# A change to a kernel

A Trainium2 kernel in Tile for eight cores. Each change is traced through the code before it is run; then its result is given, and at the end why.

## The inputs

From the reference program:

~~~python
kernel_name = 'mk_adaln_d1_jaxref_r8_efa4a6'
~~~

The reference program's inputs, by name, type and shape, before any split over the cores:

~~~text
L0_attn_x: bfloat16 [2, 1024, 256]
L0_attn_g_norm: bfloat16 [256]
L0_attn_Wq: bfloat16 [256, 2048]
L0_attn_Wkv: bfloat16 [256, 256]
L0_attn_Wout: bfloat16 [2048, 256]
L0_attn_g_out: bfloat16 [256]
L0_ffn_router_w: bfloat16 [8, 256]
L0_ffn_w1: bfloat16 [8, 352, 256]
L0_ffn_w2: bfloat16 [8, 256, 176]
L0_c: bfloat16 [2, 256]
L0_wmod: bfloat16 [256, 1536]
~~~

## The kernel

This version passes the check below.

~~~python
import concourse.tile as tile
import concourse.bass as bass
from concourse import mybir
from concourse.masks import make_identity
BF = mybir.dt.bfloat16
F16 = mybir.dt.float16
F32 = mybir.dt.float32
U32 = mybir.dt.uint32
AF = mybir.ActivationFunctionType
OP = mybir.AluOpType
AX = mybir.AxisListType
ET = mybir.EngineType
_ALL = ("core_a", "core_b", "hbm")
GROUPS = [list(range(8))]
def input_shard_spec():
    return {
        "L0_attn_x": (None, _ALL, None),
        "L0_ffn_w1": (_ALL, None, None),
        "L0_ffn_w2": (_ALL, None, None),
    }
def kernel(tc, ins, outs):
    nc = tc.nc
    from contextlib import ExitStack
    with ExitStack() as ctx:
        sb = ctx.enter_context(tc.sbuf_pool(name="sb", bufs=1))
        wk = ctx.enter_context(tc.sbuf_pool(name="wk", bufs=2))
        dram = ctx.enter_context(tc.tile_pool(name="dram", bufs=1, space=bass.MemoryType.DRAM))
        psS = ctx.enter_context(tc.psum_pool(name="psS", bufs=3))
        psO = ctx.enter_context(tc.psum_pool(name="psO", bufs=2))
        psM = ctx.enter_context(tc.psum_pool(name="psM", bufs=3))
        modd = dram.tile([4, 2, 256], F32, name="modd")
        every = [sb.tile([128, 8, 258], F16, name=f"every{b}") for b in range(2)]
        W1 = sb.tile([128, 4, 1408], BF, name="W1")
        W2d = dram.tile([8, 2, 88, 256], BF, name="W2d")
        fall = [sb.tile([128, 8, 258], BF, name="fall0")]
        fhalf = [sb.tile([64, 8, 256], BF, name=f"fhalf{i}") for i in range(2)]
        fslow = [sb.tile([128, 8, 256], BF, name=f"fslow{b}") for b in range(2)]
        cc = ctx.enter_context(tc.collective(
            replica_groups=GROUPS, sems=9,
            shared_outs=[every[0][:], every[1][:], W1[:], W2d[:], fall[0][:], *(t[:] for t in fhalf), fslow[0][:], fslow[1][:]]))
        _body(tc, nc, ins, outs[0], sb, wk, psS, psO, psM, every, W1, W2d, modd, fall, fhalf, fslow, cc)
def _body(tc, nc, ins, out, sb, wk, psS, psO, psM, every, W1, W2d, modd, fall, fhalf, fslow, cc):
    from contextlib import ExitStack
    order = ExitStack()
    order.enter_context(tc.manual_schedule(engines={ET.PE, ET.Activation, ET.DVE, ET.Pool, ET.SP}))
    x_d, wmod_d, c_d = ins["L0_attn_x"], ins["L0_wmod"], ins["L0_c"]
    V, S, G, PE = nc.vector, nc.scalar, nc.gpsimd, nc.tensor
    def pm(shape, dt=F32, name="pm"):
        return psM.tile(shape, dt, tag="pm", name=name)
    def pS(shape, dt=F32, name="s"):
        return psS.tile(shape, dt, tag="s", name=name)
    def pO(shape, dt=F32, name="o"):
        return psO.tile(shape, dt, tag="o", name=name)
    x = sb.tile([128, 2, 256], BF, name="x")
    cT = sb.tile([128, 2, 2], BF, name="cT")
    nc.sync.dma_start(out=x[:, 0, :], in_=x_d[0])
    nc.sync.dma_start(out=cT[:], in_=c_d.rearrange("b (k p) -> p b k", p=128))
    wm0 = sb.tile([128, 2, 512], BF, name="wm0")
    wmr = wmod_d.rearrange("(k p) n -> p k n", p=128)
    nc.sync.dma_start(out=wm0[:, :, 256:512], in_=wmr[:, :, 256:512])
    nc.sync.dma_start(out=wm0[:, :, 0:256], in_=wmr[:, :, 0:256])
    nc.sync.dma_start(out=x[:, 1, :], in_=x_d[1])
    gn = sb.tile([128, 2], BF, name="gn")
    nc.sync.dma_start(out=gn[:], in_=ins["L0_attn_g_norm"].rearrange("(k p) -> p k", p=128))
    wkv = sb.tile([128, 2, 256], BF, name="wkv")
    nc.sync.dma_start(out=wkv[:], in_=ins["L0_attn_Wkv"].rearrange("(k p) n -> p k n", p=128))
    wq = sb.tile([128, 2, 2048], BF, name="wq")
    wqr = ins["L0_attn_Wq"].rearrange("(k p) n -> p k n", p=128)
    for cols in (slice(0, 512), slice(512, 1024), slice(1024, 2048)):
        nc.sync.dma_start(out=wq[:, :, cols], in_=wqr[:, :, cols])
    w1o = sb.tile([88, 4, 256], BF, name="w1o")
    nc.sync.dma_start(out=w1o[:], in_=ins["L0_ffn_w1"][0].rearrange("(t p) c -> p t c", p=88))
    w2o = sb.tile([128, 2, 176], BF, name="w2o")
    nc.sync.dma_start(out=w2o[:], in_=ins["L0_ffn_w2"][0].rearrange("(t p) c -> p t c", p=128))
    rw8 = sb.tile([8, 256], BF, name="rw8")
    nc.sync.dma_start(out=rw8[:], in_=ins["L0_ffn_router_w"][:, :])
    go = sb.tile([128, 2], BF, name="go")
    nc.sync.dma_start(out=go[:], in_=ins["L0_attn_g_out"].rearrange("(k p) -> p k", p=128))
    dz = sb.tile([128, 512], BF, name="dz")
    V.memset(dz[:], 0.0)
    mhalf = sb.tile([128, 4], F32, name="mhalf")
    V.memset(mhalf[:], -0.5)
    send = [sb.tile([128, 258], F16, name=f"send{b}") for b in range(2)]
    for b in range(2):
        V.memset(send[b][:, 256:258], 1.0)
    cen = sb.tile([128, 2, 256], F16, name="cen")
    V.memset(cen[:], -1.0 / 256)
    warm = sb.tile([128, 1], F32, name="warm")
    S.activation(out=warm[:], in_=dz[:, 0:1], func=AF.Tanh)
    idb = sb.tile([128, 128], BF, name="idb")
    make_identity(nc, idb[:])
    idh = sb.tile([128, 128], F16, name="idh")
    V.tensor_copy(idh[:], idb[:])
    iota8 = sb.tile([128, 8], F32, name="iota8")
    G.iota(iota8[:], [[1, 8]], base=0, channel_multiplier=0, allow_small_or_imprecise_dtypes=True)
    ones = sb.tile([128, 1], BF, name="ones")
    V.memset(ones[:], 1.0)
    dps = pS([128, 512], name="dummy")
    def dummies(n, w=512):
        for _ in range(n):
            PE.matmul(dps[:, 0:w], dz[:, 0:128], dz[:, 0:w], start=True, stop=True)
    dummies(6)
    def stats(src, name):
        st = sb.tile([128, 6], F32, name="st_" + name)
        V.bn_stats(st[:], src)
        mv = sb.tile([128, 2], F32, name="mv_" + name)
        V.bn_aggr(mv[:], st[:])
        return mv
    def rsq(out_ap, src, eps):
        n = src.shape[-1]
        e = wk.tile([128, n], F32, name="rsq_e", bufs=6)
        V.tensor_scalar(e[:], src, eps, None, OP.add)
        G.tensor_tensor(out_ap, e[:], mhalf[:, 0:n], OP.pow)
    r1 = [sb.tile([128, 1], F32, name=f"r1_{b}") for b in range(2)]
    def x_stats(b):
        st = sb.tile([128, 6], F32, name=f"st_h1_{b}")
        V.bn_stats(st[:], x[:, b, :])
        return st
    def x_aggr(b, st):
        mv = sb.tile([128, 2], F32, name=f"mv_h1_{b}")
        V.bn_aggr(mv[:], st[:])
        rsq(r1[b][:], mv[:, 1:2], 1e-5)
        return mv
    th = sb.tile([128, 2, 2], F32, name="th")
    S.activation(out=th[:], in_=cT[:], func=AF.Tanh, scale=0.5)
    chc = sb.tile([128, 2, 2], F32, name="chc")
    G.tensor_scalar(chc[:], cT[:], 0.5, None, OP.mult)
    mv0 = x_aggr(0, x_stats(0))
    sc = sb.tile([128, 2, 2], F16, name="sc")
    V.scalar_tensor_tensor(sc[:], th[:], 1.0, chc[:], OP.add, OP.mult)
    for k in range(2):
        V.tensor_scalar(cen[:, k, k * 128:(k + 1) * 128], idb[:], -1.0 / 256, None, OP.add)
    mc = sb.tile([128, 2, 2, 2], F32, name="mc")
    for v in range(2):
        colp = pO([128, 2, 2], name="colp")
        for k in range(2):
            for kc in range(2):
                c0 = (256, 0)[v] + 128 * k
                PE.matmul(colp[:, k, :], wm0[:, kc, c0:c0 + 128], sc[:, :, kc], start=(k == 0 and kc == 0),
                          stop=(k == 1 and kc == 1), skip_group_check=True)
        mc_in = colp
        if v == 0:
            dummies(6, 128)
            V.tensor_scalar(mc[:, 0], mc_in[:], 1.0, None, OP.add)
        else:
            sa_in = mc_in
    xnT = [[sb.tile([128, 128], F16, name=f"xnT{b}{k}") for k in range(2)] for b in range(2)]
    hT0 = [[sb.tile([128, 128], F16, name=f"hT0{b}{k}") for k in range(2)] for b in range(2)]
    zf = [sb.tile([128, 256], F16, name=f"zf{b}") for b in range(2)]
    epsk = [sb.tile([128, 1], F32, name=f"epsk{b}") for b in range(2)]
    epsq = [sb.tile([128, 1], F32, name=f"epsq{b}") for b in range(2)]
    r2 = [sb.tile([128, 1], F32, name=f"r2_{b}") for b in range(2)]
    gnf = sb.tile([128, 2], F32, name="gnf")
    def z_op(b, mv):
        V.tensor_scalar(zf[b][:], x[:, b, :], mv[:, 0:1], r1[b][:], OP.subtract, OP.mult)
    def zT_mm(b, alloc):
        tp = [alloc([128, 128], F16, name="zT_ps") for _ in range(2)]
        for k in range(2):
            PE.transpose(tp[k][:], zf[b][:, k * 128:(k + 1) * 128], idh[:])
        return tp
    def hT_evac(b, tp):
        S.activation(out=hT0[b][0][:], in_=tp[0][:], func=AF.Identity, scale=mc[:, 0, 0, b:b + 1],
                     bias=mc[:, 1, 0, b:b + 1])
        V.tensor_scalar(hT0[b][1][:], tp[1][:], mc[:, 0, 1, b:b + 1], mc[:, 1, 1, b:b + 1], OP.mult, OP.add)
    def cen_mm(b):
        dp = [pm([128, 128], name="cen_ps") for _ in range(2)]
        for ko in range(2):
            for kc in range(2):
                PE.matmul(dp[ko][:], cen[:, kc, ko * 128:(ko + 1) * 128], hT0[b][kc][:],
                          start=(kc == 0), stop=(kc == 1))
        return dp
    def xnT_evac(b, dp):
        S.activation(out=xnT[b][0][:], in_=dp[0][:], func=AF.Copy, scale=gnf[:, 0:1])
        V.tensor_scalar(xnT[b][1][:], dp[1][:], gnf[:, 1:2], None, OP.mult)
    sv = [sb.tile([128, 2, 128], BF, name=f"sv{b}") for b in range(2)]
    def sv_op(b, dp):
        for k in range(2):
            S.activation(out=sv[b][:, k, :], in_=dp[k][:], func=AF.Square)
    def var_mm(b, alloc):
        vp = alloc([128, 1], name="var_ps")
        for k in range(2):
            PE.matmul(vp[:], sv[b][:, k, :], ones[:], start=(k == 0), stop=(k == 1))
        return vp
    def h_stats(b, vp):
        e = sb.tile([128, 1], F32, name=f"e_h2_{b}")
        V.tensor_scalar(e[:], vp[:], 1.0 / 256, 1e-5, OP.mult, OP.add)
        G.tensor_tensor(r2[b][:], e[:], mhalf[:, 0:1], OP.pow)
        V.tensor_scalar(epsk[b][:], e[:], 6.25e-14, None, OP.mult)
        V.tensor_scalar(epsq[b][:], e[:], 2.0 ** -12 * 1e-12, None, OP.mult)
    KV = [None, None]
    RK = [sb.tile([128, 1], F32, name=f"rk{b}") for b in range(2)]
    ssk = [sb.tile([128, 1], F32, name=f"ssk{b}") for b in range(2)]
    kn = [sb.tile([128, 128], F16, name=f"kn{b}") for b in range(2)]
    def kv_mm(b):
        KV[b] = pm([128, 256], name="kv_ps")
        for k in range(2):
            PE.matmul(KV[b][:], xnT[b][k][:], wkv[:, k, :], start=(k == 0), stop=(k == 1))
        sqk = sb.tile([128, 128], F32, name=f"sqk{b}")
        S.activation(out=sqk[:], in_=KV[b][:, 0:128], func=AF.Square, scale=0.25, accum_out=ssk[b][:])
    def v_op(b):
        V.tensor_scalar(send[b][:, 128:256], KV[b][:, 128:256], r2[b][:], None, OP.mult)
    ok = sb.tile([128, 48], F32, name="ok")
    def k_check(b):
        V.scalar_tensor_tensor(send[b][:, 257:258], ssk[b][:], RK[b][:], RK[b][:], OP.mult, OP.mult)
    def q_check(b, j, ss, r):
        c = ok[:, 16 * b + 4 * j:16 * b + 4 * j + 4]
        G.tensor_tensor(c, ss, r, OP.mult)
        G.tensor_tensor(c, c, r, OP.mult)
    def kn_op(b):
        V.tensor_scalar(kn[b][:], KV[b][:, 0:128], RK[b][:], None, OP.mult)
    def kT_op(b):
        kt = pm([128, 128], F16, name="kT_ps")
        PE.transpose(kt[:], kn[b][:], idh[:])
        V.tensor_copy(send[b][:, 0:128], kt[:])
    def head_send(b):
        cc.remote_dma_broadcast_einops(every[b][:], send[b][:], remote_sem=cc.sems[b], repeat="R p f -> S p R f")
        cc.wait_inc(cc.sems[b], 16, acquire=[every[b][:]])
    qT = [[sb.tile([128, 4, 128], F16, name=f"qT{b}{j}") for j in range(4)] for b in range(2)]
    def q_mm(b, j, alloc):
        qp = alloc([128, 4, 128], name="q_ps")
        for k in range(2):
            PE.matmul(qp[:], xnT[b][k][:], wq[:, k, j * 512:(j + 1) * 512], start=(k == 0), stop=(k == 1))
        return qp
    def q_rest(b, j, qp):
        sq = wk.tile([128, 4, 128], F32, name="sq")
        S.activation(out=sq[:], in_=qp[:], func=AF.Square, scale=0.25)
        yield
        yield
        ss = wk.tile([128, 4], F32, name="ss", bufs=4)
        V.tensor_reduce(ss[:], sq[:], axis=AX.X, op=OP.add)
        yield
        r = wk.tile([128, 4], F32, name="rq", bufs=4)
        rsq(r[:], ss[:], epsq[b][:])
        yield
        yield
        yield
        yield
        qn = wk.tile([128, 4, 128], F16, name="qn", bufs=3)
        V.tensor_tensor(qn[:], qp[:], r[:].unsqueeze(2).to_broadcast([128, 4, 128]), OP.mult)
        yield
        yield
        tp = pm([128, 4, 128], F16, name="qT_ps")
        for h in range(4):
            PE.transpose(tp[:, h, :], qn[:, h, :], idh[:])
        yield
        V.tensor_copy(qT[b][j][:], tp[:])
        q_check(b, j, ss[:], r[:])
        yield
    def q_chunk(b, j):
        qp = q_mm(b, j, pm)
        yield
        yield from q_rest(b, j, qp)
    def run(g, n=99):
        for _ in range(n):
            if next(g, 0) == 0:
                return
    z_op(0, mv0)
    tp0 = zT_mm(0, pm)
    dummies(4, 128)
    V.tensor_copy(mc[:, 1], sa_in[:])
    V.tensor_copy(gnf[:], gn[:])
    hT_evac(0, tp0)
    st1 = x_stats(1)
    dummies(1, 256)
    dp0 = cen_mm(0)
    xnT_evac(0, dp0)
    mv1 = x_aggr(1, st1)
    sv_op(0, dp0)
    kv_mm(0)
    vp0 = var_mm(0, pS)
    q0 = q_mm(0, 0, pO)
    h_stats(0, vp0)
    ss = sb.tile([128, 4], F32, name="ss0")
    sq = sb.tile([128, 4, 128], F32, name="sq0")
    rq = sb.tile([128, 4], F32, name="rq0")
    qn = sb.tile([128, 4, 128], F16, name="qn0")
    for h in range(4):
        S.activation(out=sq[:, h, :], in_=q0[:, h, :], func=AF.Square, scale=0.25, accum_out=ss[:, h:h + 1])
    rsq(RK[0][:], ssk[0][:], epsk[0][:])
    z_op(1, mv1)
    v_op(0)
    rsq(rq[:, 0:2], ss[:, 0:2], epsq[0][:])
    kn_op(0)
    k_check(0)
    tp1 = zT_mm(1, pS)
    rsq(rq[:, 2:4], ss[:, 2:4], epsq[0][:])
    kT_op(0)
    head_send(0)
    q1 = q_mm(0, 1, pO)
    wm1 = sb.tile([128, 2, 1024], BF, name="wm1")
    V.memset(wm1[0:1, 0, 0:1], 0.0)
    nc.sync.dma_start(out=wm1[:], in_=wmr[:, :, 512:1536])
    w1t = sb.tile([128, 2, 352], BF, name="w1t")
    w2t = sb.tile([88, 2, 256], BF, name="w2t")
    W2 = sb.tile([128, 11, 256], BF, name="W2")
    rwT = sb.tile([128, 2, 8], BF, name="rwT")
    p1 = pm([128, 2, 352], BF, name="w1_ps")
    for k in range(2):
        for t in range(4):
            PE.transpose(p1[:, k, t * 88:(t + 1) * 88], w1o[:, t, k * 128:(k + 1) * 128], idb[0:88, 0:88])
    def q0_norm(i):
        V.tensor_tensor(qn[:, 2 * i:2 * i + 2, :], q0[:, 2 * i:2 * i + 2, :],
                        rq[:, 2 * i:2 * i + 2].unsqueeze(2).to_broadcast([128, 2, 128]), OP.mult)
        qt0 = pm([128, 2, 128], F16, name="qT_ps")
        for h in range(2):
            PE.transpose(qt0[:, h, :], qn[:, 2 * i + h, :], idh[:])
        return qt0
    q1r = q_rest(0, 1, q1)
    run(q1r, 1)
    qt0 = q0_norm(0)
    hT_evac(1, tp1)
    V.tensor_copy(qT[0][0][:, 0:2, :], qt0[:])
    S.activation(out=w1t[:], in_=p1[:], func=AF.Copy)
    dp1 = cen_mm(1)
    xnT_evac(1, dp1)
    sv_op(1, dp1)
    qt0 = q0_norm(1)
    q_check(0, 0, ss[:], rq[:])
    V.tensor_copy(qT[0][0][:, 2:4, :], qt0[:])
    p2 = pm([88, 2, 256], BF, name="w2_ps")
    for t in range(2):
        for hh_ in range(2):
            PE.transpose(p2[:, t, hh_ * 128:(hh_ + 1) * 128], w2o[:, hh_, t * 88:(t + 1) * 88], idb[:])
    vp1 = var_mm(1, pS)
    kv_mm(1)
    S.activation(out=w2t[:], in_=p2[:], func=AF.Copy)
    h_stats(1, vp1)
    rt = pm([128, 2, 8], BF, name="rw_ps")
    for k in range(2):
        PE.transpose(rt[:, k, :], rw8[:, k * 128:(k + 1) * 128], idb[0:8, 0:8])
    S.activation(out=rwT[:], in_=rt[:], func=AF.Copy)
    run(q1r, 4)
    def head_b():
        rsq(RK[1][:], ssk[1][:], epsk[1][:])
        yield
        yield
        v_op(1)
        k_check(1)
        yield
        kn_op(1)
        yield
        yield
        yield
        kt = pm([128, 128], F16, name="kT_ps")
        PE.transpose(kt[:], kn[1][:], idh[:])
        yield
        yield
        V.tensor_copy(send[1][:, 0:128], kt[:])
        head_send(1)
        V.tensor_copy(wo[0:1, 0, 0:1], send[1][0:1, 0:1])
        nc.sync.dma_start(out=wo[:], in_=ins["L0_attn_Wout"].rearrange("(k p) n -> p k n", p=128))
        yield
    wo = sb.tile([128, 16, 256], BF, name="wo")
    W2g = sb.tile([128, 11, 256], F16, name="W2g")
    def w2_scale():
        for m in range(11):
            G.tensor_tensor(W2g[:, m, :], W2[:, m, :], GB[:, 1, :], OP.mult)
            yield
    MR = sb.tile([128, 4, 2, 256], F32, name="MR")
    G1, GB, SB, CB = (MR[:, v, :, :] for v in range(4))
    def mod_late():
        col = pm([128, 4, 2, 2], name="col")
        mms = [(v, k, kc) for v in range(4) for k in range(2) for kc in range(2)]
        for v, k, kc in mms:
            c0 = (0, 768, 256, 512)[v] + 128 * k
            PE.matmul(col[:, v, :, k], wm1[:, kc, c0:c0 + 128], sc[:, :, kc],
                      start=((v, k, kc) == mms[0]), stop=((v, k, kc) == mms[-1]), skip_group_check=True)
            if k == 1 and kc == 1 and v in (0, 1, 2):
                yield
        yield
        yield
        f = sb.tile([128, 4, 2, 2], F32, name="fs_f")
        u = sb.tile([128, 2, 2, 2], F32, name="fs_u")
        V.tensor_scalar(u[:], col[:, 0:2], -0.25, 0.25, OP.max, OP.min)
        s = sb.tile([128, 2, 2, 2], F32, name="fs_s")
        V.tensor_scalar(s[:], col[:, 0:2], 0.0, 0.5, OP.is_ge, OP.mult)
        V.tensor_tensor(u[:], col[:, 0:2], u[:], OP.subtract)
        V.tensor_copy(f[:, 2, :, :], col[:, 2, :, :])
        V.tensor_scalar(f[:, 3, :, :], col[:, 3, :, :], 1.0, None, OP.add)
        yield
        V.scalar_tensor_tensor(f[:, 0:2], s[:], -0.25, u[:], OP.add, OP.add)
        yield
        V.tensor_tensor(f[:, 0, :, :], f[:, 0, :, :], go[:].unsqueeze(1).to_broadcast([128, 2, 2]), OP.mult)
        yield
        hi = sb.tile([128, 16], F16, name="fs_hi")
        V.tensor_copy(hi[:], f[:].rearrange("p v b k -> p (v b k)"))
        yield
        lo = sb.tile([128, 16], F16, name="fs_lo")
        V.tensor_tensor(lo[:], f[:].rearrange("p v b k -> p (v b k)"), hi[:], OP.subtract)
        yield
        yield
        m = pm([16, 128], name="m1")
        PE.matmul(m[:], hi[:], idh[:], start=True, stop=False)
        PE.matmul(m[:], lo[:], idh[:], start=False, stop=True)
        yield
        rows = sb.tile([16, 128], F32, name="rows")
        V.tensor_copy(rows[:], m[:])
        nc.sync.dma_start(out=modd[:].rearrange("v b (k c) -> (v b k) c", k=2), in_=rows[:])
        nc.sync.dma_start(out=MR[:], in_=modd[:].unsqueeze(0).to_broadcast([128, 4, 2, 256]))
        yield
    def expert_send():
        cc.remote_dma_broadcast_einops(
            W1[:].rearrange("p a (r i) -> p a r i", r=8), w1t[:].rearrange("p k (a i) -> p (k a) i", a=2),
            remote_sem=cc.sems[2], repeat="R p a i -> S p a R i")
        yield
        cc.remote_dma_broadcast_einops(
            W2d[:], w2t[:], remote_sem=cc.sems[3], repeat="R p t h -> S R t p h")
        cc.wait_inc(cc.sems[2], 16, acquire=[W1[:]])
        yield
    def w2_load():
        cc.wait_inc(cc.sems[3], 16, acquire=[W2d[:]])
        nc.sync.dma_start(out=W2[:], in_=W2d[:].rearrange("r t p h -> (r t p) h").rearrange("(q m) h -> q m h", m=11))
        yield
    OT = [sb.tile([128, 16, 128], F16, name=f"OT{b}") for b in range(2)]
    Y = [None, None]
    def outproj(b, heads):
        for h in heads:
            PE.matmul(Y[b][:], OT[b][:, h, :], wo[:, h, :], start=(h == 0), stop=(h == 15))
    def group_norm(g, o, on):
        i = 2 * (g % 2)
        rl = wk.tile([128, 2, 1], F32, name="rl")
        V.reciprocal(rl[:], o[:, :, 128:129])
        V.tensor_tensor(on[:, i:i + 2, :], o[:, :, 0:128], rl[:].to_broadcast([128, 2, 128]), OP.mult)
    def group_post(b, g, o, on):
        yield
        group_norm(g, o, on)
        yield
        if g % 2 == 0 and not (b == 1 and g == 6):
            return
        hs_ = range(4) if g != 7 or b == 0 else range(2, 4)
        if b == 1 and g == 6:
            hs_ = range(2)
        yield
        if not (b == 1 and g >= 6):
            yield
        tp = pm([128, len(hs_), 128], F16, name="oT_ps")
        for a, h in enumerate(hs_):
            PE.transpose(tp[:, a, :], on[:, h, :], idh[:])
        yield
        h0 = 4 * (g // 2) + hs_[0]
        V.tensor_copy(OT[b][:, h0:h0 + len(hs_), :], tp[:])
        yield
    X1 = sb.tile([128, 2, 256], F32, name="X1")
    hT = [sb.tile([128, 2, 128], F16, name=f"hT{b}") for b in range(2)]
    wr = [sb.tile([128, 128], BF, name=f"wr{b}") for b in range(2)]
    W1v = W1[:].rearrange("p a (q m) -> p a m q", m=11)
    def post_ln(b):
        y = Y[b]
        mv = stats(y[:], f"o1_{b}")
        r = sb.tile([128, 1], F32, name=f"ro1_{b}")
        rsq(r[:], mv[:, 1:2], 1e-5)
        t = wk.tile([128, 256], F32, name="t_o")
        V.scalar_tensor_tensor(t[:], y[:], mv[:, 0:1], G1[:, b, :], OP.subtract, OP.mult)
        yield
        yield
        V.scalar_tensor_tensor(X1[:, b, :], t[:], r[:], x[:, b, :], OP.mult, OP.add)
        mv2 = stats(X1[:, b, :], f"o2_{b}")
        rr = sb.tile([128, 1], F32, name=f"ro2_{b}")
        rsq(rr[:], mv2[:, 1:2], 1e-5)
        t2 = wk.tile([128, 256], F32, name="t_o2")
        V.scalar_tensor_tensor(t2[:], X1[:, b, :], mv2[:, 0:1], CB[:, b, :], OP.subtract, OP.mult)
        yield
        yield
        h = wk.tile([128, 256], F16, name="h_o")
        V.scalar_tensor_tensor(h[:], t2[:], rr[:], SB[:, b, :], OP.mult, OP.add)
        yield
        yield
        yield
        tp = [pm([128, 128], F16, name=f"hT_ps{k}") for k in range(2)]
        for k in range(2):
            PE.transpose(tp[k][:], h[:, k * 128:(k + 1) * 128], idh[:])
        S.activation(out=hT[b][:, 0, :], in_=tp[0][:], func=AF.Copy)
        V.tensor_copy(hT[b][:, 1, :], tp[1][:])
        yield
        yield
    def router(b, scale=0.25):
        lp = pm([128, 8], name="lg_ps")
        for k in range(2):
            PE.matmul(lp[:], hT[b][:, k, :], rwT[:, k, :], start=(k == 0), stop=(k == 1))
        yield
        m8 = wk.tile([128, 8], F32, name="m8")
        i8 = wk.tile([128, 8], U32, name="i8")
        V.max_with_indices(m8[:], i8[:], lp[:])
        d = wk.tile([128, 1], F32, name="dlt")
        V.tensor_tensor(d[:], m8[:, 0:1], m8[:, 1:2], OP.subtract)
        e = wk.tile([128, 2, 8], F32, name="e12")
        V.tensor_tensor(e[:], iota8[:].unsqueeze(1).to_broadcast([128, 2, 8]),
                        i8[:, 0:2].unsqueeze(2).to_broadcast([128, 2, 8]), OP.is_equal)
        tt = wk.tile([128, 1], F32, name="tt")
        S.activation(out=tt[:], in_=d[:], func=AF.Tanh, scale=0.5)
        yield
        ed = wk.tile([128, 8], F32, name="ed")
        V.tensor_tensor(ed[:], e[:, 0, :], e[:, 1, :], OP.subtract)
        es = wk.tile([128, 8], F32, name="es")
        V.tensor_tensor(es[:], e[:, 0, :], e[:, 1, :], OP.add)
        yield
        wx = wk.tile([128, 8, 16], F16, name="wx")
        V.scalar_tensor_tensor(wx[:], ed[:].unsqueeze(2).to_broadcast([128, 8, 16]), tt[:],
                               es[:].unsqueeze(2).to_broadcast([128, 8, 16]), OP.mult, OP.add)
        yield
        yield
        wp = pm([128, 128], F16, name="wT_ps")
        PE.transpose(wp[:], wx[:].rearrange("p e i -> p (e i)"), idh[:])
        yield
        V.tensor_scalar(wr[b][:], wp[:], scale, None, OP.mult)
        ready.append(b)
        yield
    ready = []
    act = [sb.tile([128, 11, 128], BF, name=f"act{b}") for b in range(2)]
    def moe_a_mm(j0, c):
        gu = pm([128, 2, 2, 128], name="gu_ps")
        for a in range(2):
            for i in range(c):
                for k in range(2):
                    PE.matmul(gu[:, a, i, :], W1v[:, 2 * k + a, j0 + i], hT[0][:, k, :],
                              start=(k == 0 and i == 0 and a == 0), stop=(k == 1 and i == c - 1 and a == 1),
                              skip_group_check=True)
        return gu
    def moe_a_evac(c, gu):
        t = wk.tile([128, 2, 128], F32, name="ta", bufs=3)
        S.activation(out=t[:, 0:c, :], in_=gu[:, 0, 0:c, :], func=AF.Tanh, scale=0.5)
        ub = wk.tile([128, 2, 128], BF, name="uba", bufs=6)
        S.activation(out=ub[:, 0:c, :], in_=gu[:, 1, 0:c, :], func=AF.Copy)
        return t, ub
    def moe_a_gate(c, gu):
        s1 = wk.tile([128, 2, 128], BF, name="sa_", bufs=6)
        S.activation(out=s1[:, 0:c, :], in_=gu[:, 0, 0:c, :], func=AF.Silu)
        return s1
    def moe_a_up(c, gu):
        ub = wk.tile([128, 2, 128], BF, name="uba", bufs=6)
        S.activation(out=ub[:, 0:c, :], in_=gu[:, 1, 0:c, :], func=AF.Copy, scale=2.0)
        return ub
    def moe_a_silu(c, gu):
        return moe_a_gate(c, gu), moe_a_up(c, gu)
    def moe_a_s(c, gu, t):
        s1 = wk.tile([128, 2, 128], BF, name="sa_", bufs=6)
        V.scalar_tensor_tensor(s1[:, 0:c, :], t[:, 0:c, :], 1.0, gu[:, 0, 0:c, :], OP.add, OP.mult)
        return s1
    def w_bc(b, n):
        return wr[b][:].unsqueeze(1).to_broadcast([128, n, 128])
    def moe_a_act(j0, c, s1, ub):
        u1 = wk.tile([128, 2, 128], BF, name="ua_", bufs=3)
        G.tensor_tensor(u1[:, 0:c, :], ub[:, 0:c, :], w_bc(0, c), OP.mult)
        G.tensor_tensor(act[0][:, j0:j0 + c, :], s1[:, 0:c, :], u1[:, 0:c, :], OP.mult)
    half = []
    def moe_a_pairs(js):
        for j0 in js:
            gu = moe_a_mm(j0, 2)
            yield
            t, ub = moe_a_evac(2, gu)
            yield
            half.append((j0, 2, moe_a_s(2, gu, t), ub))
            yield
    def moe_a_products():
        for _ in range(3):
            while not (half and ready):
                yield
            moe_a_act(*half.pop(0))
            yield
    CH = [(0, 4), (4, 4), (8, 3)]
    def moe_half(b, a, m0, n, dst):
        for i in range(n):
            for k in range(2):
                PE.matmul(dst[:, i, :], W1v[:, 2 * k + a, m0 + i], hT[b][:, k, :],
                          start=(k == 0 and i == 0), stop=(k == 1 and i == n - 1), skip_group_check=True)
    def moe_silu(m0, n, alloc):
        gp = alloc([128, 4, 128], name="g_ps")
        moe_half(1, 0, m0, n, gp)
        s1 = wk.tile([128, 4, 128], BF, name="s1", bufs=3)
        S.activation(out=s1[:, 0:n, :], in_=gp[:, 0:n, :], func=AF.Silu)
        return s1
    def moe_g(b, m0, n, alloc):
        gp = alloc([128, 4, 128], name="g_ps")
        moe_half(b, 0, m0, n, gp)
        t = wk.tile([128, 4, 128], F32, name="mt", bufs=3)
        S.activation(out=t[:, 0:n, :], in_=gp[:, 0:n, :], func=AF.Tanh, scale=0.5)
        return gp, t
    def moe_u(b, m0, n, alloc):
        up = alloc([128, 4, 128], name="u_ps")
        moe_half(b, 1, m0, n, up)
        ub = wk.tile([128, 4, 128], BF, name="ub", bufs=3)
        S.activation(out=ub[:, 0:n, :], in_=up[:, 0:n, :], func=AF.Copy)
        return ub
    def moe_s(m0, n, gp, t):
        s1 = wk.tile([128, 4, 128], BF, name="s1", bufs=3)
        V.scalar_tensor_tensor(s1[:, 0:n, :], t[:, 0:n, :], 1.0, gp[:, 0:n, :], OP.add, OP.mult)
        return s1
    def moe_m(m0, n, s1, ub):
        m1 = wk.tile([128, 4, 128], BF, name="m1_", bufs=3)
        V.tensor_tensor(m1[:, 0:n, :], s1[:, 0:n, :], ub[:, 0:n, :], OP.mult)
        return m1
    def down_mm(b, y2, m0, n):
        w = W2g if b else W2
        for m in range(m0, m0 + n):
            PE.matmul(y2[:], act[b][:, m, :], w[:, m, :], start=(m == 0), stop=(m == 10))
    fins = [sb.tile([128, 258], BF, name="fin0")]
    def guard():
        for b in range(2):
            V.tensor_copy(ok[:, 32 + 8 * b:40 + 8 * b], every[b][:, :, 257])
            yield
        V.tensor_scalar(ok[:], ok[:], 4.0, None, OP.is_le)
        yield
        V.memset(fins[0][:, 257:258], 0.0)
        V.tensor_reduce(fins[0][:, 256:257], ok[:], axis=AX.X, op=OP.min)
        yield
    def fin_send(b, fin, dst, sem):
        cc.remote_dma_broadcast_einops(dst[:], fin[:], remote_sem=sem, repeat="R p f -> S p R f")
        cc.wait_inc(sem, 16, acquire=[dst[:]])
        nc.sync.dma_start(out=out[b].rearrange("(r p) c -> p r c", p=128), in_=dst[:, :, 0:256])
    def fin_op(b, y2):
        fh = sb.tile([128, 256], BF, name="finh")
        for i in range(2):
            rows = slice(64 * i, 64 * i + 64)
            V.tensor_tensor(fh[rows, :], y2[rows, :], X1[rows, b, :], OP.add)
            sem = cc.sems[5 if i == 0 else 8]
            cc.remote_dma_broadcast_einops(fhalf[i][:], fh[rows, :], remote_sem=sem, repeat="R p f -> S p R f")
            cc.wait_inc(sem, 16, acquire=[fhalf[i][:]])
        for i in range(2):
            nc.sync.dma_start(out=out[b].rearrange("(r i p) c -> i p r c", i=2, p=64)[i], in_=fhalf[i][:])
    steps = [(b, g, j) for b in range(2) for g in range(8) for j in range(4)]
    N = len(steps)
    P = [None] * N
    def qk(i):
        b, g, j = steps[i]
        s = pS([128, 2, 2, 128], name="s")
        for u in range(2):
            PE.matmul(s[:, u, :, :], every[b][:, 2 * j + u, 0:128], qT[b][g // 2][:, 2 * (g % 2):2 * (g % 2) + 2, :],
                      start=(u == 0), stop=(u == 1), skip_group_check=True)
        p = wk.tile([128, 2, 2, 128], BF, name="p", bufs=4)
        S.activation(out=p[:], in_=s[:], func=AF.Exp)
        P[i] = p
    def chain(*gs):
        for g in gs:
            yield from g
    def post_a():
        Y[0] = pm([128, 256], name="y_ps0")
        outproj(0, range(12))
        yield
        outproj(0, range(12, 16))
        yield
        yield from post_ln(0)
        active.append(router(0))
        active.append(chain(moe_a_pairs((0, 2, 4))))
        active.append(moe_a_products())
    starts = {
        0: [q1r, q_chunk(0, 2), head_b()],
        6: [q_chunk(0, 3)],
        13: [mod_late()],
        4: [expert_send()],
        18: [w2_load()],
        14: [q_chunk(1, 0)],
        20: [q_chunk(1, 1)],
        25: [q_chunk(1, 2)],
        30: [q_chunk(1, 3)],
        36: [post_a()],
        39: [w2_scale()],
        48: [guard()],
    }
    active = []
    qk(0)
    qk(1)
    o = None
    for i in range(N):
        b, g, j = steps[i]
        if i + 2 < N:
            qk(i + 2)
        if j == 0:
            o = pO([128, 2, 129], name="o")
        for u in range(2):
            for h in range(2):
                PE.matmul(o[:, h, :], P[i][:, u, h, :], every[b][:, 2 * j + u, 128:257],
                          start=(j == 0 and u == 0 and h == 0), stop=(j == 3 and u == 1 and h == 1),
                          skip_group_check=True)
        if j == 3:
            if g % 2 == 0:
                on = wk.tile([128, 4, 128], F16, name="on")
            active.insert(0, group_post(b, g, o, on))
        active += starts.get(i, [])
        for f in list(active):
            if next(f, 0) == 0:
                active.remove(f)
    dps2 = pS([128, 512], name="dummy2")
    def dummies2(n, w=512):
        for _ in range(n):
            PE.matmul(dps2[:, 0:w], dz[:, 0:128], dz[:, 0:w], start=True, stop=True)
    last, *others = active
    run(last, 2)
    Y[1] = pS([128, 256], name="y_ps1")
    outproj(1, range(10))
    run(last, 1)
    outproj(1, range(10, 14))
    run(last)
    outproj(1, range(14, 16))
    S.activation(out=warm[:], in_=dz[:, 0:1], func=AF.Silu)
    ln = post_ln(1)
    for f in others:
        run(f)
    gu5 = moe_a_mm(10, 1)
    gu3 = moe_a_mm(6, 2)
    gu4 = moe_a_mm(8, 2)
    s5, ub5 = moe_a_silu(1, gu5)
    ub3 = moe_a_up(2, gu3)
    ub4 = moe_a_up(2, gu4)
    s3 = moe_a_gate(2, gu3)
    s4 = moe_a_gate(2, gu4)
    run(ln, 1)
    ua5 = wk.tile([128, 128], BF, name="ua5")
    V.tensor_tensor(ua5[:], ub5[:, 0, :], wr[0][:], OP.mult)
    ua3 = wk.tile([128, 2, 128], BF, name="ua3")
    G.tensor_tensor(ua3[:], ub3[:], w_bc(0, 2), OP.mult)
    ua4 = wk.tile([128, 2, 128], BF, name="ua4")
    G.tensor_tensor(ua4[:], ub4[:], w_bc(0, 2), OP.mult)
    y2a = pO([128, 256], name="y2_ps")
    down_mm(0, y2a, 0, 6)
    dummies2(2)
    run(ln, 2)
    V.tensor_tensor(act[0][:, 10, :], s5[:, 0, :], ua5[:], OP.mult)
    V.tensor_tensor(act[0][:, 6:8, :], s3[:], ua3[:], OP.mult)
    dummies2(4)
    run(ln, 1)
    V.tensor_tensor(act[0][:, 8:10, :], s4[:], ua4[:], OP.mult)
    run(ln, 3)
    down_mm(0, y2a, 6, 5)
    run(ln)
    t_f = wk.tile([128, 256], F32, name="t_f")
    V.tensor_tensor(t_f[:], y2a[:], GB[:, 0, :], OP.mult)
    G.tensor_tensor(fins[0][:, 0:256], t_f[:], X1[:, 0, :], OP.add)
    fin_send(0, fins[0], fall[0], cc.sems[4])
    rt = router(1, 0.5)
    run(rt, 1)
    (a0, n0), (a1, n1), (a2, n2) = CH
    run(rt, 1)
    s0 = moe_silu(a0, n0, pS)
    run(rt, 3)
    u0 = moe_u(1, a0, n0, pS)
    s1_ = moe_silu(a1, n1, pS)
    run(rt)
    def act_op(m0, n, m):
        V.tensor_tensor(act[1][:, m0:m0 + n, :], m[:, 0:n, :], w_bc(1, n), OP.mult)
    u1 = moe_u(1, a1, n1, pO)
    act_op(a0, n0, moe_m(a0, n0, s0, u0))
    s2_ = moe_silu(a2, n2, pO)
    act_op(a1, n1, moe_m(a1, n1, s1_, u1))
    u2 = moe_u(1, a2, n2, pS)
    act_op(a2, n2, moe_m(a2, n2, s2_, u2))
    bad = sb.tile([128, 1], BF, name="bad")
    okr = sb.tile([128, 1], F32, name="okr")
    V.tensor_reduce(okr[:], fall[0][:, :, 256], axis=AX.X, op=OP.min)
    V.tensor_scalar(bad[:], okr[:], 1.0, None, OP.is_lt)
    y2 = pS([128, 256], name="y2_ps")
    down_mm(1, y2, 0, 11)
    nbad = pm([1, 1], name="nbad")
    PE.matmul(nbad[:], bad[:], ones[:], start=True, stop=True)
    fin_op(1, y2)
    nbi = sb.tile([1, 1], mybir.dt.int32, name="nbi")
    V.tensor_copy(nbi[:], nbad[:])
    order.close()
    rv = nc.values_load(nbi[0:1, 0:1], min_val=0, max_val=128)
    def slow_attention(b):
        for h in range(16):
            sp = [pS([128, 4, 128], name="s") for _ in range(2)]
            m2 = wk.tile([128, 2], F32, name="sl_m2")
            for u in range(2):
                PE.matmul(sp[u][:], qT[b][h // 4][:, h % 4, :], every[b][:, 4 * u:4 * u + 4, 0:128], start=True, stop=True)
                V.tensor_reduce(m2[:, u:u + 1], sp[u][:], axis=AX.XY, op=OP.max)
            nm = wk.tile([128, 1], F32, name="sl_nm")
            V.tensor_tensor(nm[:], m2[:, 0:1], m2[:, 1:2], OP.max)
            V.tensor_scalar(nm[:], nm[:], -1.0, None, OP.mult)
            p = wk.tile([128, 8, 128], F16, name="sl_p")
            l2 = wk.tile([128, 2], F32, name="sl_l2")
            for u in range(2):
                S.activation(out=p[:, 4 * u:4 * u + 4, :], in_=sp[u][:], func=AF.Exp, bias=nm[:], accum_out=l2[:, u:u + 1])
            rl = wk.tile([128, 1], F32, name="sl_rl")
            V.tensor_tensor(rl[:], l2[:, 0:1], l2[:, 1:2], OP.add)
            V.reciprocal(rl[:], rl[:])
            tp = pm([128, 8, 128], F16, name="sl_pT")
            for k in range(8):
                PE.transpose(tp[:, k, :], p[:, k, :], idh[:])
            pT = wk.tile([128, 8, 128], F16, name="sl_pTs")
            V.tensor_copy(pT[:], tp[:])
            o = pO([128, 128], name="sl_o")
            for k in range(8):
                PE.matmul(o[:], pT[:, k, :], every[b][:, k, 128:256], start=(k == 0), stop=(k == 7))
            on = wk.tile([128, 128], F16, name="sl_on")
            V.tensor_scalar(on[:], o[:], rl[:], None, OP.mult)
            tp2 = pm([128, 128], F16, name="sl_oT")
            PE.transpose(tp2[:], on[:], idh[:])
            V.tensor_copy(OT[b][:, h, :], tp2[:])
    with tc.If(rv > 0):
        for b in range(2):
            slow_attention(b)
            Y[b] = pm([128, 256], name="sl_y")
            outproj(b, range(16))
            run(post_ln(b))
            run(router(b))
            for m0, n in CH:
                g = moe_g(b, m0, n, pS)
                u = moe_u(b, m0, n, pS)
                ms = moe_m(m0, n, moe_s(m0, n, *g), u)
                V.tensor_tensor(act[b][:, m0:m0 + n, :], ms[:, 0:n, :], w_bc(b, n), OP.mult)
            y2 = pO([128, 256], name="sl_y2")
            for m in range(11):
                PE.matmul(y2[:], act[b][:, m, :], W2[:, m, :], start=(m == 0), stop=(m == 10))
            t = wk.tile([128, 256], F32, name="t_f")
            V.tensor_tensor(t[:], y2[:], GB[:, b, :], OP.mult)
            fin = sb.tile([128, 256], BF, name=f"sl_fin{b}")
            V.tensor_tensor(fin[:], t[:], X1[:, b, :], OP.add)
            fin_send(b, fin, fslow[b], cc.sems[6 + b])
~~~

## The check

Each version is built for the chip and then run in the instruction-level simulator with its race detector on. The run must end, and the outputs must be finite and agree with the reference within bounds. A version can fail by a data race, a semaphore race, a deadlock, NaN or inf, wrong values, a read of memory that it has not written, or a refusal by the build. The simulator fills memory that was never written with NaN and refuses most reads of bytes that still belong to an earlier tile. Tile gives a tile its slot at its first write; tiles of one tag take their slots in the order in which the code first writes them, while other ready work may be reordered; a deadlock over slots is found when the kernel is built.

## Change 1, to the kernel above

~~~diff
--- before.py
+++ after.py
@@ -119,13 +119,15 @@
     def x_aggr(b, st):
         mv = sb.tile([128, 2], F32, name=f"mv_h1_{b}")
         V.bn_aggr(mv[:], st[:])
+        return mv
+    def r1_op(b, mv):
         rsq(r1[b][:], mv[:, 1:2], 1e-5)
-        return mv
     th = sb.tile([128, 2, 2], F32, name="th")
     S.activation(out=th[:], in_=cT[:], func=AF.Tanh, scale=0.5)
     chc = sb.tile([128, 2, 2], F32, name="chc")
     G.tensor_scalar(chc[:], cT[:], 0.5, None, OP.mult)
     mv0 = x_aggr(0, x_stats(0))
+    r1_op(0, mv0)
     sc = sb.tile([128, 2, 2], F16, name="sc")
     V.scalar_tensor_tensor(sc[:], th[:], 1.0, chc[:], OP.add, OP.mult)
     for k in range(2):
@@ -181,12 +183,13 @@
         for k in range(2):
             PE.matmul(vp[:], sv[b][:, k, :], ones[:], start=(k == 0), stop=(k == 1))
         return vp
+    eh = [sb.tile([128, 1], F32, name=f"eh{b}") for b in range(2)]
     def h_stats(b, vp):
-        e = sb.tile([128, 1], F32, name=f"e_h2_{b}")
-        V.tensor_scalar(e[:], vp[:], 1.0 / 256, 1e-5, OP.mult, OP.add)
-        G.tensor_tensor(r2[b][:], e[:], mhalf[:, 0:1], OP.pow)
-        V.tensor_scalar(epsk[b][:], e[:], 6.25e-14, None, OP.mult)
-        V.tensor_scalar(epsq[b][:], e[:], 2.0 ** -12 * 1e-12, None, OP.mult)
+        V.tensor_scalar(epsk[b][:], vp[:], 6.25e-14 / 256, 6.25e-19, OP.mult, OP.add)
+        V.tensor_scalar(epsq[b][:], vp[:], 2.0 ** -20 * 1e-12, 2.0 ** -12 * 1e-17, OP.mult, OP.add)
+        V.tensor_scalar(eh[b][:], vp[:], 1.0 / 256, 1e-5, OP.mult, OP.add)
+    def r2_op(b):
+        G.tensor_tensor(r2[b][:], eh[b][:], mhalf[:, 0:1], OP.pow)
     KV = [None, None]
     RK = [sb.tile([128, 1], F32, name=f"rk{b}") for b in range(2)]
     ssk = [sb.tile([128, 1], F32, name=f"ssk{b}") for b in range(2)]
@@ -263,8 +266,9 @@
     st1 = x_stats(1)
     dummies(1, 256)
     dp0 = cen_mm(0)
+    mv1 = x_aggr(1, st1)
     xnT_evac(0, dp0)
-    mv1 = x_aggr(1, st1)
+    r1_op(1, mv1)
     sv_op(0, dp0)
     kv_mm(0)
     vp0 = var_mm(0, pS)
@@ -277,15 +281,17 @@
     for h in range(4):
         S.activation(out=sq[:, h, :], in_=q0[:, h, :], func=AF.Square, scale=0.25, accum_out=ss[:, h:h + 1])
     rsq(RK[0][:], ssk[0][:], epsk[0][:])
+    r2_op(0)
     z_op(1, mv1)
-    v_op(0)
+    S.activation(out=send[0][:, 128:256], in_=KV[0][:, 128:256], func=AF.Copy, scale=r2[0][:])
+    tp1 = zT_mm(1, pS)
     rsq(rq[:, 0:2], ss[:, 0:2], epsq[0][:])
     kn_op(0)
     k_check(0)
-    tp1 = zT_mm(1, pS)
     rsq(rq[:, 2:4], ss[:, 2:4], epsq[0][:])
     kT_op(0)
     head_send(0)
+    hT_evac(1, tp1)
     q1 = q_mm(0, 1, pO)
     wm1 = sb.tile([128, 2, 1024], BF, name="wm1")
     V.memset(wm1[0:1, 0, 0:1], 0.0)
@@ -295,7 +301,7 @@
     W2 = sb.tile([128, 11, 256], BF, name="W2")
     rwT = sb.tile([128, 2, 8], BF, name="rwT")
     p1 = pm([128, 2, 352], BF, name="w1_ps")
-    for k in range(2):
+    def w1_T(k):
         for t in range(4):
             PE.transpose(p1[:, k, t * 88:(t + 1) * 88], w1o[:, t, k * 128:(k + 1) * 128], idb[0:88, 0:88])
     def q0_norm(i):
@@ -307,32 +313,34 @@
         return qt0
     q1r = q_rest(0, 1, q1)
     run(q1r, 1)
+    w1_T(0)
+    dp1 = cen_mm(1)
+    w1_T(1)
     qt0 = q0_norm(0)
-    hT_evac(1, tp1)
-    V.tensor_copy(qT[0][0][:, 0:2, :], qt0[:])
-    S.activation(out=w1t[:], in_=p1[:], func=AF.Copy)
-    dp1 = cen_mm(1)
     xnT_evac(1, dp1)
     sv_op(1, dp1)
+    V.tensor_copy(qT[0][0][:, 0:2, :], qt0[:])
     qt0 = q0_norm(1)
     q_check(0, 0, ss[:], rq[:])
     V.tensor_copy(qT[0][0][:, 2:4, :], qt0[:])
+    S.activation(out=w1t[:], in_=p1[:], func=AF.Copy)
     p2 = pm([88, 2, 256], BF, name="w2_ps")
     for t in range(2):
         for hh_ in range(2):
             PE.transpose(p2[:, t, hh_ * 128:(hh_ + 1) * 128], w2o[:, hh_, t * 88:(t + 1) * 88], idb[:])
     vp1 = var_mm(1, pS)
     kv_mm(1)
-    S.activation(out=w2t[:], in_=p2[:], func=AF.Copy)
     h_stats(1, vp1)
-    rt = pm([128, 2, 8], BF, name="rw_ps")
-    for k in range(2):
-        PE.transpose(rt[:, k, :], rw8[:, k * 128:(k + 1) * 128], idb[0:8, 0:8])
-    S.activation(out=rwT[:], in_=rt[:], func=AF.Copy)
-    run(q1r, 4)
+    V.tensor_copy(w2t[:], p2[:])
+    run(q1r, 2)
     def head_b():
         rsq(RK[1][:], ssk[1][:], epsk[1][:])
-        yield
+        r2_op(1)
+        yield
+        rt = pm([128, 2, 8], BF, name="rw_ps")
+        for k in range(2):
+            PE.transpose(rt[:, k, :], rw8[:, k * 128:(k + 1) * 128], idb[0:8, 0:8])
+        V.tensor_copy(rwT[:], rt[:])
         yield
         v_op(1)
         k_check(1)
~~~

### Trace

1. The hunks in order.
 - `x_aggr` loses its `rsq`. A new `r1_op(b, mv)` holds it and is called for b=0 right after `x_aggr`.
 - `h_stats` writes `epsk`, `epsq` and a new `eh[b]` straight from `vp`. A new `r2_op` does the Pool pow into `r2[b]`.
 - `x_aggr(1, st1)` moves above `xnT_evac(0, dp0)`, with `r1_op(1, mv1)` after it.
 - After `q_mm(0, 0, pO)`: `r2_op(0)`; an ACT copy of the V half of `KV[0]` into `send[0]` in place of `v_op(0)`; `zT_mm(1, pS)` earlier; `hT_evac(1, tp1)` right after `head_send(0)`.
 - The `p1` transposes become `w1_T(k)`, called around `cen_mm(1)`. `q0_norm(0)` now follows `cen_mm(1)`, and the ACT read of `p1` moves down. Tag `pm`, 3 slots, is touched.
 - `w2t` is copied by DVE. The `rw_ps` transposes move into `head_b` with a DVE copy. `run(q1r, 4)` becomes `run(q1r, 2)`. `head_b` also calls `r2_op(1)`.

2. `r1_op`: is `r1[b]` written before `z_op(b, mv)` reads it? For b=0, `r1_op(0, mv0)` precedes `z_op(0, mv0)`. For b=1, `r1_op(1, mv1)` precedes `z_op(1, mv1)`. `mv1` is returned by `x_aggr(1, st1)` two lines earlier. Closed.

3. `h_stats` arithmetic. Before, e = vp/256 + 1e-5 and epsk = e·6.25e-14. Now epsk = vp·6.25e-14/256 + 6.25e-19, the same product. Before, epsq = e·2^-12·1e-12. Now vp·2^-20·1e-12 + 2^-12·1e-17, and 2^-12/256 = 2^-20, so it agrees. The constants are normal fp32 numbers (about 2.4e-21 at the smallest). `eh[b]` is written in `h_stats` before `r2_op(b)` in both calls. `r2_op` uses Pool on SBUF only. Each DVE op has one PSUM tensor input. Closed.

4. The ACT copy `send[0][:, 128:256]` from `KV[0]` with `scale=r2[0][:]`. `r2[0]` is written by `r2_op(0)` two lines above. PSUM is readable by ScalarE, and the Trainium skill's ScalarE page allows a per-partition `[128,1]` scale. The output is F16 in SBUF. `head_send(0)` comes later. Closed.

5. `pS` slots with `tp1` moved up. First writes: `dps`, `vp0`, `tp1[0]`, `tp1[1]`. The last use of `dps` is `dummies(1, 256)`, before `cen_mm(0)`. So the fourth tile finds that slot free. `vp1` follows `hT_evac(1, tp1)`. Closed.

6. `pm` slots around `w1_T`. First writes in order: `p1` (w1_T(0)), `dp1[0]`, `dp1[1]`, then `qt0` of `q0_norm(0)`. Three slots are held when `qt0` is reached on PE, and `p1` stays live until the later `w1t` copy. Does `qt0` wait on something behind it? `dp1[0]` is freed by the ACT Copy in `xnT_evac(1, dp1)` and the ACT Square in `sv_op(1, dp1)`. ACT order is `hT_evac(1)`, the Square of `q1`, that Copy, the two Squares, then `w1t`. None needs `qt0`. On DVE, the `qn` multiply and then `xnT_evac` stand ahead of the copy from `qt0`. So no cycle: PE waits for ACT, and ACT waits only for earlier PE work. The second `qt0` finds `dp1[1]` or the first `qt0` freed by earlier lines. `p2` comes after the `w1t` copy. Closed.

7. `w2t` and `rwT` by DVE. Both are BF SBUF outputs from one PSUM input. `expert_send` reads `w2t` at iteration 5, and `w2t` is written before the loop. `rwT` is written in `head_b` at i=1, while `router` is started by `post_a` after i=36. `r2_op(1)` at i=0 precedes `v_op(1)`. Closed.

8. `run(q1r, 4)` became `run(q1r, 2)`. The generator `q_rest(0, 1, q1)` delivers `qT[0][1]`. Is that still in time? Its segments, each ended by a yield: 1 Square; 2 nothing; 3 `V.tensor_reduce(ss[:]...)`; 4 `rsq(r[:]...)`; 5, 6, 7 nothing; 8 the `qn` multiply; 9 nothing; 10 the `qT_ps` transposes; 11 `V.tensor_copy(qT[b][j][:], tp[:])`. `run` advances once per count, since a yielded None is not equal to 0.

9. Before the change: `run(q1r, 1)` does segment 1 and `run(q1r, 4)` does 2 to 5. The loop takes it from `starts[0]`, one segment per iteration: i=0 is segment 6, i=2 is 8, i=4 is 10, i=5 is 11. The copy into `qT[0][1]` is thus issued during i=5.

10. After the change: `run(q1r, 1)` does segment 1 and `run(q1r, 2)` does 2 and 3. Then i=0 is segment 4, i=1 to 3 are 5 to 7, i=4 is 8, i=5 is 9, i=6 is 10, i=7 is 11. The copy into `qT[0][1]` is issued during i=7.

11. Who reads `qT[0][1]` first? `qk(i)` reads `qT[b][g // 2]`. Step 8 is b=0, g=2, j=0, so it reads `qT[0][1][:, 0:2, :]`. `qk(i + 2)` runs at the head of the iteration, so `qk(8)` is issued at i=6 and `qk(9)` at i=7, both ahead of `for f in list(active)`. In the old version the write at i=5 came just before `qk(8)` at i=6, with no slack. Now the write at i=7 comes after both reads.

12. Could a dependency put the write first all the same? Tile takes dependencies from the order of the accesses in the code. With the read first, the later copy is ordered behind the read. Also, PE is in the `manual_schedule` set, and `qk(8)` stands ahead of the segment-10 transposes of `q1r` on PE; those feed the copy. No other line writes `qT[0][1]`: the tile is `sb.tile([128, 4, 128], F16, name=f"qT{b}{j}")`, with no memset. So the PE matmuls of `qk(8)` and `qk(9)` take a moving operand whose tile has had no write at all. The suspicion stands.

13. The other `q_chunk` generators. `q_chunk(0, 2)` from i=0 has one extra segment in front, so its copy is at i=11, while `qk(16)` is at i=14. `q_chunk(0, 3)` from i=6 copies at i=17, while `qk(24)` is at i=22. Only `q1r` is late.

14. The `pO` side of the same delay: `o` for g=1 is first written at i=4, while `q0`'s slot holds o of g=0 and `q1` is held until segment 8, now also at i=4. The `qn` multiply on DVE needs no PE work from i=4, and neither does `group_norm` of g=0, so no slot cycle appears there.

15. Weighing. The one fault found is certain on every schedule: `qk(8)` reads `qT[0][1]` at i=6, before its only fast-path write at i=7. The expected report is a read of a tile never written, met at the build or on the first such matmul. NaN spreading to scores would be the consequence if the read were let through, and comes second.

Verdict before the run: it reads memory that it has not written, or goes out of bounds (chance of passing: 3 in 100).

### Result

The version deadlocked.

~~~text
concourse.bass_interp.DeadlockException: Deadlock detected!
Tile q_ps_522 (needed by I-523, InstMatmult from kernel.py::225) is waiting for a slot of tag 'pm' of pool 'psM' (bufs=3); all of that tag's slots are held by kT_ps_520, qT_ps_515, q_ps_429.
If the tiles on a line above must be live at the same time, raise bufs= for their tag or give some of them another tag.
Core 0, ins I-524, InstMatmult from kernel.py::225 deadlocked waiting for instruction I-523, InstMatmult from kernel.py::225 to start in instruction I-524
Core 0, ins I-526, InstMatmult from kernel.py::635 deadlocked waiting for instruction I-524, InstMatmult from kernel.py::225 to start in instruction I-526
Core 0, ins I-527, InstMatmult from kernel.py::635 deadlocked waiting for instruction I-526, InstMatmult from kernel.py::635 to start in instruction I-527
Core 0, ins I-529, InstActivation from kernel.py::638 deadlocked waiting for instruction I-527, InstMatmult from kernel.py::635 to complete in instruction I-529
Core 0, ins I-529, InstActivation from kernel.py::638 deadlocked waiting for instruction I-526, InstMatmult from kernel.py::635 to complete in instruction I-529
Core 0, ins I-530, InstMatmult from kernel.py::679 deadlocked waiting for instruction I-527, InstMatmult from kernel.py::635 to start in instruction I-530
Core 0, ins I-531, InstMatmult from kernel.py::679 deadlocked waiting for instruction I-530, InstMatmult from kernel.py::679 to start in instruction I-531
Core 0, ins I-532, InstMatmult from kernel.py::679 deadlocked waiting for instruction I-531, InstMatmult from kernel.py::679 to start in instruction I-532
Core 0, ins I-533, InstMatmult from kernel.py::679 deadlocked waiting for instruction I-532, InstMatmult from concourse/kernel
~~~

## Trying a fix

Steps 10 to 12. I-523 and I-524 are the i=6 `q_mm` of `q_chunk(0, 3)`. qT_ps_515 is freed only by the i=7 copy, ordered behind `qk(9)`, I-526 and I-527, which queue behind I-524. kT_ps_520 and q_ps_429 stay until i=8.

~~~diff
--- before.py
+++ after.py
@@ -333,5 +333,5 @@
     h_stats(1, vp1)
     V.tensor_copy(w2t[:], p2[:])
-    run(q1r, 2)
+    run(q1r, 4)
     def head_b():
         rsq(RK[1][:], ssk[1][:], epsk[1][:])
~~~

With five segments run before the loop, `q1r` transposes at i=4 and copies at i=5, ahead of `qk(8)` at i=6. Then only kT_ps_520 and q_ps_429 hold `pm` slots when q_ps_522 is written. The moved `rw_ps` makes three with `KV[1]` and q_ps_429 at i=1, but its copy follows at once and `kn_op(1)` frees another at i=3. A fault hidden later is the remaining risk; it weighs little. Chance of passing: 90 in 100.

The patched version passed the check.

The run confirms that the build orders the kernel and that the check passes; the patched version was not run on a chip. The patch cures the fault: `qk(8)` and `qk(9)` again read `qT[0][1]` after its copy. It gives up the change's two-segment delay of `q1r`, so `rsq` for `q1` is issued before the loop again. A count of 3 would put the copy at i=6, still behind `qk(8)`.

## Why change 1 failed

Tile orders accesses by their place in the code. A copy written after a read of its destination must wait for that read. With PE in `manual_schedule`, a read that stands behind an allocation cannot overtake it. If the allocation in turn needs the slot that this copy frees, the order closes on itself. The full slots and the PE queue up to `qk(9)` are in the message, which is cut before it reaches the copy; the copy's wait for `qk(9)` comes from the order of the code.

Before the change the copy at i=5 stood ahead of `qk(8)`, so it waited for no read of `qT[0][1]`, and the `qT_ps` slot was free again before `q_chunk(0, 3)` asked for one at i=6.

On a chip. The build stops while the instructions are being ordered, so no program exists and nothing reaches a chip.

The trace in hindsight. Steps 10 to 12 found the late `q1r`, its copy at i=7 after `qk(8)` and `qk(9)`, and even said the copy is ordered behind those reads. The trace then drew only the unwritten read from that order. Step 6 counted `pm` slots only before the loop, and step 14 counted only `pO`; no step counted `pm` at i=6, where segment 10, `head_b`, `q_chunk(0, 2)` and the new `q_chunk(0, 3)` make four tiles on three slots.

Step 15 therefore ranked the wrong symptom first: ordering at build comes before any read. The unwritten read is real in the code and was masked here.

To carry over. When a change shifts a generator's segments, recount the live tiles of each tag in the iterations it moves into, and test whether the release of a slot must follow any instruction, here a read, that stands behind the waiting allocation on the same in-order engine.
